# A change to a kernel

A Trainium2 kernel in raw Bass. Each change is traced through the code before it is run; then its result is given, and at the end why.

## The inputs

The reference program's inputs, by name, type and shape:

~~~text
x: float32 [2, 2048, 512]
cond_1024: float32 [2, 512]
itok_BxS_2_50255: int32 [2, 2048]
L0_cond_W: float32 [512, 1024]
L0_cond_b: float32 [512]
L0_cond_alpha: float32 [512]
L1_cond_time_maa_k: float32 [512]
L1_cond_time_maa_r: float32 [512]
L1_cond_w_recept: float32 [512, 512]
L1_cond_w_key: float32 [16, 512, 1024]
L1_cond_w_value: float32 [16, 1024, 512]
L2_cond_W_z: float32 [512, 512]
L2_cond_U_z: float32 [512, 512]
L2_cond_C_z: float32 [512, 512]
L2_cond_b_z: float32 [512]
L2_cond_W_r: float32 [512, 512]
L2_cond_U_r: float32 [512, 512]
L2_cond_C_r: float32 [512, 512]
L2_cond_b_r: float32 [512]
L2_cond_W: float32 [512, 512]
L2_cond_U: float32 [512, 512]
L2_cond_C: float32 [512, 512]
L2_cond_b: float32 [512]
L3_cond_base_layer: float32 [512, 512]
L3_cond_w1: float32 [512, 512]
L3_cond_b1: float32 [512]
L3_cond_w2: float32 [512, 8192]
L3_cond_b2: float32 [8192]
L3_cond_ln_g: float32 [512]
L3_cond_ln_b: float32 [512]
~~~

## The kernel

This version passes the check below. Parts that the changes do not touch are left out, as marked.

~~~python
import concourse.bass as bass
from concourse import mybir
from contextlib import ExitStack
F32 = mybir.dt.float32
BF16 = mybir.dt.bfloat16
I32 = mybir.dt.int32
ALU = mybir.AluOpType
ACT = mybir.ActivationFunctionType
AX_X = mybir.AxisListType.X
P = 128
B = 2
T = 2048
D = 512
NG = 4
KC = D // P
S = KC * B
TC = 256
NCH = T // TC
TOKC = TC * B
# ... lines 20 to 34 stand in the diff
LN_EPS = 1e-5
NPIECE = 2 * D * RANK // D
HASH = 5099 % E
def clear_semaphores(nc, sems):
    with nc.Block() as block:
        @block.vector
        def _(dve):
            for sem in sems:
                dve.sem_clear(sem)
def steps8(t, n):
    return t[:, n * S:(n + 1) * S]
def grouped(t):
    return t.rearrange("p (c b) -> p c b", b=B)
def turned(t):
    return t[:, 0:P].rearrange("p (c r) -> p c r", c=KC)[:, :, 0:B]
def wait_alone(k, engine, sem, value):
    engine.wait_ge(sem, value)
    engine.sem_inc(k.passed, 1)
def matvec(pe, bank, w, h):
    for k in range(KC):
        for j in range(NG):
            last = pe.matmul(bank[32 * j:32 * j + B, 0:P], h[:, k, :], w[:, k, j * P:(j + 1) * P],
# ... lines 57 to 64 left out
def conditioning(nc, k, dram):
    with ExitStack() as ctx:
        sb = lambda n, s, d=F32: ctx.enter_context(nc.sbuf_tensor(n, s, d))
        sem = lambda n: ctx.enter_context(nc.semaphore(n))
# ... lines 69 to 76 left out
        ones = sb("ones", [P, P])
        cen = sb("centred", [P, S])
        sq = sb("squares", [P, S])
# ... lines 80 to 82 left out
        hid = sb("hidden", [P, S])
        loads, loads2, low_loaded = sem("c_loads"), sem("c_base"), sem("c_low")
        w2_in = [sem("c_w2_even"), sem("c_w2_odd")]
        xw_ps, xw_ready = sem("c_xw_ps"), sem("c_xw_ready")
        xw_out = [sem("c_xw_out_even"), sem("c_xw_out_odd")]
        v, pes, acts, lowps, lowuse = sem("c_dve"), sem("c_pe"), sem("c_act"), sem("c_lowps"), sem("c_lowuse")
# ... lines 89 to 91 left out
        def _(sp):
# ... lines 93 to 98 left out
            with sp.Fori(0, NPIECE // 2) as i:
                for s in range(2):
                    sp.wait_ge(xw_ready, 2 * i + s + 1)
                    sp.dma_start(w2[:, s], dram["w2"][:, bass.ds(2 * i + s, 1)].rearrange("p o k n -> p (o k) n")).then_inc(w2_in[s], 16)
# ... lines 103 to 113 left out
        def _(dve):
            n = [0]
            def step(ins):
                n[0] += 1
                ins.then_inc(v, 1)
                dve.wait_ge(v, n[0])
# ... lines 120 to 145 left out
            with dve.Fori(0, NPIECE // 2) as i:
                for s in range(2):
                    dve.wait_ge(xw_ps, 2 * i + s + 3)
                    dve.wait_ge(xw_out[s], 16 * i + 16)
                    dve.tensor_tensor(xw[:, s], bank[6 + s][0:B, :], b2[:, s], ALU.add).then_inc(xw_ready, 1)
            dve.wait_ge(loads2, 16)
            for b in range(B):
                for c in range(KC):
                    dve.wait_ge(lowps, b * KC + c + 1)
                    dve.tensor_tensor(k.layer[:, b, c, :], base[:, c, :], bank[(b * KC + c) % 2][:, :], ALU.add).then_inc(lowuse, 1)
            dve.wait_ge(lowuse, B * KC)
        @block.scalar
        def _(act):
# ... lines 159 to 161 left out
            act.activation(hid[:], hp[:], ACT.Gelu).then_inc(acts, 1)
            act.sem_inc(xw_out[0], 16)
            act.sem_inc(xw_out[1], 16)
            with act.Fori(0, NPIECE // 2) as i:
                for s in range(2):
                    act.wait_ge(xw_ready, 2 * i + s + 3)
                    act.dma_start(dram["xw"][:, bass.ds(2 * i + s, 1), :].rearrange("b o n -> b (o n)"), xw[:, s]).then_inc(xw_out[s], 16)
        @block.tensor
        def _(pe):
            def over_features(out, lhs, rhs):
                for c in range(KC):
                    last = pe.matmul(out, lhs(c), rhs(c), start=(c == 0), stop=(c == KC - 1))
                return last
            pe.sem_inc(xw_ps, 2)
# ... lines 176 to 178 left out
            over_features(bank[0][:, 0:2], lambda c: ones[:], lambda c: cond[:, c, :]).then_inc(pes, 1)
            pe.wait_ge(v, 6)
            over_features(bank[1][:, 0:2], lambda c: ones[:], lambda c: grouped(sq[:])[:, c, :]).then_inc(pes, 1)
            for g in range(3):
                for o in range(KC):
                    last = over_features(bank[2 + g][:, o * B:(o + 1) * B], lambda c: cw[:, g, c, o, :], lambda c: cond[:, c, :])
                last.then_inc(pes, 1)
            pe.wait_ge(v, 14)
            for o in range(KC):
                last = over_features(bank[5][:, o * B:(o + 1) * B], lambda c: w1[:, c, o, :], lambda c: grouped(ae[:])[:, c, :])
            last.then_inc(pes, 1)
            pe.wait_ge(acts, 2)
            with pe.Fori(0, NPIECE // 2) as i:
                for s in range(2):
                    pe.wait_ge(w2_in[s], 32 * i + 32)
                    pe.wait_ge(xw_ready, 2 * i + s + 1)
                    over_features(bank[6 + s][0:B, :], lambda c: grouped(hid[:])[:, c, :], lambda c: w2[:, s, c, :]).then_inc(xw_ps, 1)
# ... lines 196 to 202 left out
def routing(nc, k, dram):
    with ExitStack() as ctx:
        sb = lambda n, s, d=F32: ctx.enter_context(nc.sbuf_tensor(n, s, d))
        sem = lambda n: ctx.enter_context(nc.semaphore(n))
        tok = sb("tok", [P, NT], I32)
        ei = sb("expert_i", [P, NT], I32)
        ef = sb("expert", [P, NT])
        iota_e = sb("iota_e", [P, E], I32)
        iota_n = sb("iota_n", [P, NT], I32)
        iota_ef = sb("iota_ef", [P, E])
        trash = sb("trash", [P, NT])
        hot = sb("one_hot", [P, NT, E])
        tot = sb("totals", [P, NT, E])
        run = [sb("run_a", [P, NT, E]), sb("run_b", [P, NT, E])]
        pos = sb("pos", [P, NT])
# ... lines 218 to 236 stand in the diff
            pool.iota(iota_n[:], pattern=[[P, NT]], base=E * CAP, channel_multiplier=1).then_inc(made, 1)
            pool.memset(upto[:], 1.0).then_inc(made, 1)
            pool.memset(k.ident[:], 0.0).then_inc(made, 1)
            pool.memset(ones[:], 1.0).then_inc(made, 1)
            pool.memset(zeros[:], 0.0).then_inc(made, 1)
            pool.wait_ge(made, 6)
            pool.affine_select(out=upto[:], in_=upto[:], pattern=[[1, P]], compare_op=ALU.is_ge, fill=0.0, base=0, channel_multiplier=-1).then_inc(made, 1)
            pool.affine_select(out=k.ident[:], in_=k.ident[:], pattern=[[-1, P]], compare_op=ALU.not_equal, fill=1.0, base=0, channel_multiplier=1).then_inc(made, 1)
        @block.vector
        def _(dve):
            n = [0]
            def step(ins):
                n[0] += 1
                ins.then_inc(v, 1)
                dve.wait_ge(v, n[0])
            dve.wait_ge(tok_in, 16)
            dve.wait_ge(made, 6)
            step(dve.tensor_scalar(ei[:], tok[:], E - 1, None, ALU.bitwise_and))
            step(dve.tensor_scalar(ei[:], ei[:], HASH, None, ALU.mult))
            step(dve.tensor_scalar(ei[:], ei[:], E - 1, None, ALU.bitwise_and))
            step(dve.tensor_copy(ef[:], ei[:]))
            step(dve.tensor_copy(iota_ef[:], iota_e[:]))
            step(dve.tensor_copy(trash[:], iota_n[:]))
            step(dve.tensor_tensor(hot[:], ef[:].unsqueeze(2).to_broadcast([P, NT, E]), iota_ef[:].unsqueeze(1).to_broadcast([P, NT, E]), ALU.is_equal))
            dve.wait_ge(counted, 1)
            step(dve.tensor_copy(tot[:].rearrange("p n e -> p (n e)"), k.banks[1][:, :]))
            step(dve.tensor_copy(run[0][:], tot[:]))
            a = 0
            d = 1
            while d < NT:
                step(dve.tensor_copy(run[1 - a][:, 0:d], run[a][:, 0:d]))
# ... lines 268 to 280 stand in the diff
            step(dve.tensor_copy(k.put[:], dif[:]))
            step(dve.tensor_scalar(slot[:], slot[:], -float(E * CAP), None, ALU.add))
# ... lines 283 to 288 stand in the diff
            pe.wait_ge(v, 7)
# ... lines 290 to 295 stand in the diff
    tag = k.next_run()
    with ExitStack() as ctx:
        sb = lambda n, s, d=F32: ctx.enter_context(nc.sbuf_tensor(n + tag, s, d))
        sems = []
        def sem(n):
            sems.append(ctx.enter_context(nc.semaphore(n + tag)))
            return sems[-1]
        loads, ready = sem("s_loads"), sem("s_ready")
        if with_l:
            wh = sb("l_wh", [P, KC, D])
            wz = sb("l_wz", [P, KC, KC, P])
            vecs = sb("l_b_alpha", [P, 2, KC])
            leak = sb("leak", [P, S])
# ... lines 309 to 311 left out
            warm = sb("warm", [P, D], BF16)
            tl = sb("l_t", [P, P])
            pl, gl, gx, hl, up = (sb(n, [P, S]) for n in ("l_pre", "l_gate", "l_gate_x", "l_h_leak", "l_update"))
            l_proj, l_projected, l_staged, l_ps, l_pre, l_gate, l_chain, l_h, l_added = (sem("l_" + n) for n in (
                "proj", "projected", "staged", "ps", "pre", "gate", "chain", "h", "added"))
            bl = k.banks[7]
        if with_g:
# ... lines 319 to 323 left out
            pz, pr, ph, gz, gr, gh, rh, zh, keep = (sb(n, [P, S]) for n in (
                "pre_z", "pre_r", "pre_h", "gate_z", "gate_r", "cand", "rh", "z_cand", "keep_h"))
            g_proj, g_projected, g_staged, g_added = (sem("g_" + n) for n in ("proj", "projected", "staged", "added"))
            r_ps, z_ps, h_ps, pre_r, pre_z, pre_h, r_gate, z_gate, cand, rh_ready, g_chain, g_h = (sem("g_" + n) for n in (
# ... lines 328 to 342 left out
        def _(pe):
            pe.wait_ge(loads, n_loads)
            pe.wait_ge(ready, 1)
            with pe.Fori(0, CM) as c:
                if with_l:
                    for o in range(KC):
                        if with_g:
                            pe.wait_ge(g_projected, c * (3 * KC) + KC)
                        for q in range(KC):
                            last = pe.matmul(k.banks[o][:, :], wz[:, q, o, :], chunk_steps(k.A, leaky * CM + c)[:, :, q, :],
                                             start=(q == 0), stop=(q == KC - 1))
                        last.then_inc(l_proj, 1)
                if with_g:
                    for g in range(3):
                        for o in range(KC):
# ... lines 358 to 360 left out
                            for q in range(KC):
                                last = pe.matmul(k.banks[o][:, :], wg[:, g, q, o, :], chunk_steps(k.A, gru * CM + c)[:, :, q, :],
# ... lines 363 to 381 left out
        def _(act):
# ... lines 383 to 386 left out
            with act.Fori(0, CM) as c:
# ... lines 388 to 394 left out
                if with_g:
                    act.wait_ge(g_added, c * (2 * NBLK) + 2)
                    for g in range(3):
                        for o in range(KC):
                            act.wait_ge(g_proj, c * (3 * KC) + g * KC + o + 1)
                            for b in range(B):
                                last = act.activation(xg[:, g].rearrange("p (t c b) -> p t c b", c=KC, b=B)[:, :, o, b],
# ... lines 402 to 424 left out
        def _(pool):
# ... lines 426 to 443 left out
            with pool.Fori(0, CM) as c:
# ... lines 445 to 454 left out
                with pool.Fori(0, NBLK - 1) as i:
                    for half, a, b in halves():
# ... lines 457 to 461 left out
                        if with_g:
                            pool.tensor_copy(g_ring[:, :, a:b], xg[:, :, bass.ds(ahead, HB * S)]).then_inc(g_staged, 1)
# ... lines 464 to 466 left out
        def _(dve):
            if with_l:
# ... lines 469 to 473 left out
                dve.sem_inc(l_h, 1)
            if with_g:
                for t in (bz, br, bh):
                    dve.memset(t[:, 0:P], 0.0)
                dve.sem_inc(g_h, 1)
# ... lines 479 to 485 left out
            def pre_activation(bank, t, x, out, ps, st, chain, links, done):
# ... lines 487 to 489 left out
                dve.tensor_tensor(grouped(out[:]), turned(t), grouped(x), ALU.add).then_inc(done, 1)
            with dve.Fori(0, CM) as c:
                with dve.Fori(0, NBLK) as i:
                    for u in range(U):
                        st = c * TC + i * U + u
                        if with_l:
# ... lines 496 to 498 left out
                            dve.tensor_tensor(hl[:], steps8(k.h_leaky, (u - 1) % U), leak[:], ALU.mult).then_inc(l_chain, 1)
# ... lines 500 to 505 left out
                        if with_l:
                            dve.wait_ge(l_gate, st + 1)
                            dve.tensor_tensor(gx[:], gl[:], steps8(x_ring, u), ALU.mult).then_inc(l_chain, 1)
                            dve.wait_ge(l_chain, 4 * st + 3)
                            dve.tensor_tensor(up[:], gx[:], hl[:], ALU.add).then_inc(l_chain, 1)
                        if with_g:
                            dve.wait_ge(r_gate, st + 1)
                            dve.tensor_tensor(rh[:], gr[:], h, ALU.mult).then_inc(rh_ready, 1)
                            pre_activation(bz, tz, steps8(g_ring[:, Z], u), pz, z_ps, st, g_chain, 5 * st + 2, pre_z)
                            dve.wait_ge(z_gate, st + 1)
                            dve.scalar_tensor_tensor(keep[:], gz[:], -1.0, h, ALU.add, ALU.mult).then_inc(g_chain, 1)
                            pre_activation(bh, th, steps8(g_ring[:, H], u), ph, h_ps, st, g_chain, 5 * st + 4, pre_h)
                            dve.wait_ge(cand, st + 1)
                            dve.tensor_tensor(zh[:], gz[:], gh[:], ALU.mult).then_inc(g_chain, 1)
                            dve.wait_ge(g_chain, 5 * st + 5)
                            if u % HB == 0:
                                dve.wait_ge(g_added, (c * NBLK + i) * 2 + u // HB + 1)
                            dve.tensor_tensor(steps8(k.h_gru, u), zh[:], keep[:], ALU.subtract).then_inc(g_h, 1)
    clear_semaphores(nc, sems)
def experts(nc, k, dram, m):
    tag = k.next_run()
    with ExitStack() as ctx:
        sb = lambda n, s, d=F32: ctx.enter_context(nc.sbuf_tensor(n + tag, s, d))
        sems = []
        def sem(n):
# ... lines 531 to 537 stand in the diff
            "maa_in", "shifted", "mixed", "rows_t", "rows_ready", "idx_ready", "scattered", "rows_free"))
        with ExitStack() as c1:
            dx = c1.enter_context(nc.sbuf_tensor("dx" + tag, [P, TC, KC, B], F32))
            xk = c1.enter_context(nc.sbuf_tensor("xk" + tag, [P, KC, B, TC], F32))
            rows = c1.enter_context(nc.sbuf_tensor("rows" + tag, [P, TPC, D], F32))
            put = [c1.enter_context(nc.sbuf_tensor(f"put{n}" + tag, [P, 1], I32)) for n in range(TPC)]
            block = c1.enter_context(nc.Block())
            @block.sync
            def _(sp):
                sp.dma_start(maa[:], dram["maa"]).then_inc(maa_in, 16)
                for s in range(2):
                    sp.dma_start(key[s][:], dram["w_key"][s]).then_inc(w_in[s], 16)
                    sp.dma_start(val[s][:], dram["w_value"][s]).then_inc(w_in[s], 16)
            @block.vector
            def _(dve):
                dve.wait_ge(maa_in, 16)
                dve.sem_inc(mixed, 1)
                with dve.Fori(0, CM) as c:
                    now = chunk_steps(k.A, m * CM + c)
                    dve.tensor_copy(k.before[:, bass.ds((m * CM + c + 1) * S, S)], k.A[:, bass.ds((m * CM + c + 1) * (TC * S), S)]).then_inc(shifted, 1)
                    minus_previous(dve, dx, k, now, m * CM + c).then_inc(shifted, 1)
                    dve.wait_ge(shifted, 2 * c + 2)
                    dve.wait_ge(rows_t, c * TPC + TPC)
                    for o in range(KC):
                        last = dve.scalar_tensor_tensor(xk[:, o].rearrange("p b t -> p t b"), dx[:, :, o, :], maa[:, 0, o:o + 1],
                                                 now[:, :, o, :], ALU.mult, ALU.add)
                    last.then_inc(mixed, 1)
                    dve.wait_ge(mixed, c + 2)
                    wait_alone(k, dve, rows_free, c + 1)
                    for n in range(TPC):
                        last = dve.tensor_copy(put[n][:], k.put[:, bass.ds((m * CM + c) * TH + (n // TH) * (NT // B) + n % TH, 1)])
                    last.then_inc(idx_ready, 1)
            @block.tensor
            def _(pe):
                pe.sem_inc(rows_t, TPC)
                with pe.Fori(0, CM) as c:
                    pe.wait_ge(mixed, c + 2)
                    for n in range(TPC):
                        pe.wait_ge(rows_ready, c * TPC + n + 1)
                        for o in range(KC):
                            last = pe.transpose(k.banks[n][:, o * P:(o + 1) * P], xk[:, o, n // TH, (n % TH) * P:(n % TH + 1) * P], k.ident[:])
                        last.then_inc(rows_t, 1)
            @block.scalar
            def _(act):
                act.sem_inc(rows_ready, TPC)
                with act.Fori(0, CM) as c:
                    act.wait_ge(rows_free, c + 1)
                    for n in range(TPC):
                        act.wait_ge(rows_t, c * TPC + n + 1 + TPC)
                        act.activation(rows[:, n, :], k.banks[n][:, :], ACT.Copy).then_inc(rows_ready, 1)
            @block.gpsimd
            def _(pool):
                pool.sem_inc(rows_free, 1)
                with pool.Fori(0, CM) as c:
                    pool.wait_ge(idx_ready, c + 1)
                    for n in range(TPC):
                        wait_alone(k, pool, rows_ready, c * TPC + n + 1 + TPC)
                        pool.indirect_dma_start(out=dram["expert_in"][:, :], out_offset=bass.IndirectOffsetOnAxis(ap=put[n][:, 0:1], axis=0),
                                                in_=rows[:, n, :], in_offset=None).then_inc(scattered, 16)
# ... lines 597 to 679 stand in the diff
    with ExitStack() as ctx:
        sb = lambda n, s, d=F32: ctx.enter_context(nc.sbuf_tensor(n + tag, s, d))
        sems = []
        def sem(n):
            sems.append(ctx.enter_context(nc.semaphore(n + tag)))
            return sems[-1]
        maa = sb("maa_again", [P, 2, KC])
        wr = sb("w_recept", [P, KC, KC, P])
        dx = sb("dxr", [P, TC, KC, B])
        xr = sb("xr", [P, KC, TOKC])
        r = sb("recept", [P, KC, TC, B])
        get = [sb(f"get{n}", [P, 1], I32) for n in range(TPC)]
        y = sb("y_rows", [P, TPC, D])
        ry = sb("r_times_y", [P, TPC, KC, P])
        loads, shifted, mixed, r_ps, r_ready, idx_ready, yt_ps, mulled, added = (sem("g_" + n) for n in (
            "loads", "shifted", "mixed", "r_ps", "r_ready", "idx_ready", "yt_ps", "mulled", "added"))
        gathered = [sem(f"g_gathered{n}") for n in range(TPC)]
        block = ctx.enter_context(nc.Block())
        @block.sync
        def _(sp):
            sp.dma_start(maa[:], dram["maa"]).then_inc(loads, 16)
            sp.dma_start(wr[:], dram["w_recept"]).then_inc(loads, 16)
        @block.vector
        def _(dve):
            dve.wait_ge(loads, 32)
            dve.sem_inc(mulled, TPC)
            with dve.Fori(0, CM) as i:
                now = chunk_steps(k.A, m * CM + i)
                wait_alone(k, dve, yt_ps, i * TPC + TPC)
                for n in range(TPC):
                    last = dve.tensor_copy(get[n][:], k.get[:, bass.ds((m * CM + i) * TH + (n // TH) * (NT // B) + n % TH, 1)])
                last.then_inc(idx_ready, 1)
                minus_previous(dve, dx, k, now, m * CM + i).then_inc(shifted, 1)
                dve.wait_ge(shifted, i + 1)
                dve.wait_ge(r_ps, i * KC + KC)
                for o in range(KC):
                    last = dve.scalar_tensor_tensor(xr[:, o].rearrange("p (t b) -> p t b", b=B), dx[:, :, o, :], maa[:, 1, o:o + 1],
                                                    now[:, :, o, :], ALU.mult, ALU.add)
                last.then_inc(mixed, 1)
                dve.wait_ge(r_ready, i * KC + 2 * KC)
                for n in range(TPC):
                    b, h = n // TH, n % TH
                    dve.wait_ge(yt_ps, i * TPC + n + 1 + TPC)
                    dve.tensor_tensor(ry[:, n], r[:, :, h * P:(h + 1) * P, b], k.banks[4 + n][:, :].rearrange("p (c t) -> p c t", c=KC), ALU.mult).then_inc(mulled, 1)
                    dve.wait_ge(mulled, i * TPC + n + 1 + TPC)
                    here = k.A[:, bass.ds(S + (m * CM + i) * (TC * S) + h * (P * S), P * S)].rearrange("p (t c b) -> p c t b", c=KC, b=B)[:, :, :, b]
                    dve.tensor_tensor(here, here, ry[:, n], ALU.add).then_inc(added, 1)
                dve.wait_ge(added, (i + 1) * TPC)
        @block.tensor
        def _(pe):
            pe.wait_ge(loads, 32)
            pe.sem_inc(yt_ps, TPC)
            pe.sem_inc(r_ps, KC)
            with pe.Fori(0, CM) as i:
                pe.wait_ge(mixed, i + 1)
                pe.wait_ge(r_ready, i * KC + KC)
                for o in range(KC):
                    for q in range(KC):
                        last = pe.matmul(k.banks[o][:, :], wr[:, q, o, :], xr[:, q, :], start=(q == 0), stop=(q == KC - 1))
                    last.then_inc(r_ps, 1)
                for n in range(TPC):
                    pe.wait_ge(gathered[n], 16 * i + 16)
                    pe.wait_ge(mulled, i * TPC + n + 1)
                    for o in range(KC):
                        last = pe.transpose(k.banks[4 + n][:, o * P:(o + 1) * P], y[:, n, o * P:(o + 1) * P], k.ident[:])
                    last.then_inc(yt_ps, 1)
        @block.scalar
        def _(act):
            act.sem_inc(r_ready, KC)
            with act.Fori(0, CM) as i:
                act.wait_ge(mulled, i * TPC + TPC)
                for o in range(KC):
                    act.wait_ge(r_ps, i * KC + o + 1 + KC)
                    act.activation(r[:, o].rearrange("p t b -> p (t b)"), k.banks[o][:, :], ACT.Sigmoid).then_inc(r_ready, 1)
        @block.gpsimd
        def _(pool):
            with pool.Fori(0, CM) as i:
                pool.wait_ge(idx_ready, i + 1)
                wait_alone(k, pool, yt_ps, i * TPC + TPC)
                for n in range(TPC):
                    pool.indirect_dma_start(out=y[:, n, :], out_offset=None, in_=dram["expert_out"][:, :],
                                            in_offset=bass.IndirectOffsetOnAxis(ap=get[n][:, 0:1], axis=0)).then_inc(gathered[n], 16)
    clear_semaphores(nc, sems)
def adapted_output(nc, k, dram, out):
    with ExitStack() as ctx:
        sem = lambda n: ctx.enter_context(nc.semaphore(n))
        o_sb = [ctx.enter_context(nc.sbuf_tensor(f"out_sb{s}", [P, TC * S], F32)) for s in range(2)]
        out_ps, out_ready = sem("o_ps"), sem("o_ready")
        stored = [sem("o_stored0"), sem("o_stored1")]
        block = ctx.enter_context(nc.Block())
        @block.tensor
        def _(pe):
            with pe.Fori(0, NCH) as c:
                for o in range(KC):
                    pe.wait_ge(out_ready, c * KC + o + 1)
                    for b in range(B):
                        for q in range(KC):
                            last = pe.matmul(k.banks[o][:, b * TC:(b + 1) * TC], k.layer[:, b, q, o * P:(o + 1) * P],
                                             chunk_steps(k.A, c)[:, :, q, b], start=(q == 0 and b == 0), stop=(q == KC - 1),
                                             skip_group_check=True)
                    last.then_inc(out_ps, 1)
        @block.vector
        def _(dve):
            dve.sem_inc(out_ready, KC)
            dve.sem_inc(stored[0], 16)
            dve.sem_inc(stored[1], 16)
            with dve.Fori(0, NCH // 2) as i:
                for s in range(2):
                    c = 2 * i + s
                    dve.wait_ge(stored[s], 16 * i + 16)
                    for o in range(KC):
                        dve.wait_ge(out_ps, c * KC + o + 1)
                        dve.scalar_tensor_tensor(o_sb[s][:].rearrange("p (t c b) -> p b t c", c=KC, b=B)[:, :, :, o],
                                                 chunk_steps(k.A, c)[:, :, o, :].rearrange("p t b -> p b t"), 2.0,
                                                 k.banks[o][:, :].rearrange("p (b t) -> p b t", b=B), ALU.mult, ALU.add).then_inc(out_ready, 1)
        @block.sync
        def _(sp):
            with sp.Fori(0, NCH // 2) as i:
                for s in range(2):
                    c = 2 * i + s
                    sp.wait_ge(out_ready, c * KC + 2 * KC)
                    sp.dma_start(out[:, bass.ds(c * (TC * S), TC * S)], o_sb[s][:]).then_inc(stored[s], 16)
# ... lines 802 to 808 left out
def cond_resid_program(nc, dram, out):
    dram["xw"] = nc.dram_tensor("adapter_rows", (B, NPIECE, D), F32, kind="Internal").ap()
    dram["expert_in"] = nc.dram_tensor("expert_in", (E * CAP + NTOK, D), F32, kind="Internal").ap()
    dram["expert_out"] = nc.dram_tensor("expert_out", (E * CAP + 1, D), F32, kind="Internal").ap()
    with ExitStack() as ctx:
        k = Kept()
        keep = lambda n, s, d=F32: ctx.enter_context(nc.sbuf_tensor(n, s, d))
        k.A = keep("acts", [P, (T + 1) * S])
        k.layer = keep("layer", [P, B, KC, D])
        k.vg = keep("gru_const", [P, 3, S])
        k.bgru = keep("gru_bias", [P, 3, KC])
        k.ident = keep("ident", [P, P])
        k.h_leaky = keep("h_leaky", [P, U * S])
        k.h_gru = keep("h_gru", [P, U * S])
# ... lines 823 to 828 stand in the diff
        conditioning(nc, k, dram)
        routing(nc, k, dram)
# ... lines 831 to 845 stand in the diff
    import numpy as np
    import concourse.bacc as bacc
    from concourse.bass_utils import run_bass_kernel_spmd
    def features_first(a, *axes):
        a = np.ascontiguousarray(a)
        for ax in sorted((x % a.ndim for x in axes), reverse=True):
            s = a.shape
            a = a.reshape(s[:ax] + (4, 4, 32) + s[ax + 1:])
            a = np.moveaxis(a, ax + 1, ax)
            a = a.reshape(s[:ax] + (4, 128) + s[ax + 1:])
        return a
    def moving(w):
        return np.ascontiguousarray(features_first(w, 0).transpose(1, 0, 2))
    def stationary(w):
        return np.ascontiguousarray(features_first(w, 0, 1).transpose(1, 0, 2, 3))
    def vector(v):
        return features_first(v, 0).T
# ... lines 863 to 869 stand in the diff
    b2 = a["L3_cond_b2"].reshape(2, 4, 4, 32, RANK).transpose(0, 4, 2, 1, 3).reshape(1, NPIECE * D)
    arrays = {
        "x": x.reshape(P, T * S),
        "cond": features_first(a["cond_1024"], 1).transpose(2, 1, 0).reshape(P, S),
        "tok": a["itok_BxS_2_50255"].reshape(NT, P).T,
        "wh": moving(w0[:, :D].T),
        "wz": stationary(w0[:, D:].T),
        "l0v": np.stack([vector(a["L0_cond_b"]), vector(a["L0_cond_alpha"])], 1),
        "maa": np.stack([vector(a["L1_cond_time_maa_k"]), vector(a["L1_cond_time_maa_r"])], 1),
        "w_recept": stationary(a["L1_cond_w_recept"].T),
        "w_key": wk,
        "w_value": wv,
        "ug": np.stack([moving(a["L2_cond_" + n]) for n in ("U_z", "U_r", "U")]),
# ... lines 883 to 885 left out
        "base": stationary(a["L3_cond_base_layer"]).reshape(P, KC, D),
        "w1": stationary(a["L3_cond_w1"]),
        "w2": w2,
        "b2": np.broadcast_to(b2, (B, NPIECE * D)),
# ... lines 890 to 893 left out
    dram = {n[3:]: nc.dram_tensor(n, v.shape, mybir.dt.from_np(v.dtype), kind="ExternalInput").ap() for n, v in arrays.items()}
# ... lines 895 to 898 left out
~~~

## The check

Each version is built for the chip and then run in the instruction-level simulator with its race detector on. The run must end, and the outputs must be finite and agree with the reference within bounds. A version can fail by a data race, a semaphore race, a deadlock, NaN or inf, wrong values, a read of memory that it has not written, or a refusal by the build. The simulator fills memory that was never written with NaN and refuses most reads of bytes that still belong to an earlier tile.

## Change 1, to the kernel above

~~~diff
--- before.py
+++ after.py
@@ -20,15 +20,17 @@
 U = 32
 HB = U // 2
 NBLK = TC // U
-NM = 2
+NM = 4
 CM = NCH // NM
 E = 16
 F = 1024
 FC = F // P
 CAP = B * T // E
-SC = CAP // P
+PASSES = CAP // P
+FH = F // 512
 NTOK = B * T
 NT = NTOK // P
+Q = NT // B // NM
 TPC = TOKC // P
 TH = TC // P
 RANK = 8
@@ -218,19 +220,23 @@
         keep = sb("keep", [P, NT])
         slot = sb("slot", [P, NT])
         dif = sb("dif", [P, NT])
+        rank = sb("rank", [P, NT])
+        late = sb("late", [P, NT])
+        pairs = sb("pairs_f", [1, 2 * NM])
         upto = sb("upto", [P, P])
         ones = sb("r_ones", [P, P])
         zeros = sb("r_zeros", [P, D])
-        tok_in, made, v, counted, zero_out = sem("r_tok"), sem("r_made"), sem("r_dve"), sem("r_counted"), sem("r_zero_out")
+        tok_in, made, v, counted, late_made, late_counted, zero_out = (sem("r_" + n) for n in (
+            "tok", "made", "dve", "counted", "late_made", "late_counted", "zero_out"))
         block = ctx.enter_context(nc.Block())
         @block.sync
         def _(sp):
             sp.dma_start(tok[:], dram["tok"]).then_inc(tok_in, 16)
             sp.wait_ge(made, 6)
-            for n in range(E * SC):
+            for n in range(E * PASSES):
                 sp.dma_start(dram["expert_in"][n * P:(n + 1) * P, :], zeros[:]).then_inc(zero_out, 16)
             sp.dma_start(dram["expert_out"][E * CAP:E * CAP + 1, :], zeros[0:1, :]).then_inc(zero_out, 16)
-            sp.wait_ge(zero_out, 16 * (E * SC + 1))
+            sp.wait_ge(zero_out, 16 * (E * PASSES + 1))
         @block.gpsimd
         def _(pool):
             pool.iota(iota_e[:], pattern=[[1, E]], base=0, channel_multiplier=0).then_inc(made, 1)
@@ -268,13 +274,35 @@
                 step(dve.tensor_tensor(run[1 - a][:, d:NT], run[a][:, d:NT], run[a][:, 0:NT - d], ALU.add))
                 a = 1 - a
                 d *= 2
-            step(dve.tensor_tensor(tot[:], run[a][:], tot[:], ALU.subtract))
-            step(dve.tensor_tensor(tot[:], tot[:], k.banks[0][:, :].rearrange("p (n e) -> p n e", e=E), ALU.add))
-            step(dve.tensor_tensor(tot[:], tot[:], hot[:], ALU.mult))
-            step(dve.tensor_reduce(pos[:], tot[:], AX_X, ALU.add))
+            within = k.banks[0][:, :].rearrange("p (n e) -> p n e", e=E)
+            def place(out, before):
+                step(dve.tensor_tensor(before[:], before[:], within, ALU.add))
+                step(dve.tensor_tensor(before[:], before[:], hot[:], ALU.mult))
+                step(dve.tensor_reduce(out[:], before[:], AX_X, ALU.add))
+            step(dve.tensor_tensor(run[a][:], run[a][:], tot[:], ALU.subtract))
+            place(pos, run[a])
             step(dve.tensor_scalar(keep[:], pos[:], float(CAP), None, ALU.is_le))
-            step(dve.tensor_scalar(slot[:], ef[:], float(CAP), -1.0, ALU.mult, ALU.add))
-            step(dve.tensor_tensor(slot[:], slot[:], pos[:], ALU.add))
+            tiles = lambda t: t[:].rearrange("p (g q) e -> p g q e", q=Q)
+            a = 0
+            d = 1
+            step(dve.tensor_copy(run[0][:], tot[:]))
+            while d < Q:
+                step(dve.tensor_copy(tiles(run[1 - a])[:, :, 0:d], tiles(run[a])[:, :, 0:d]))
+                step(dve.tensor_tensor(tiles(run[1 - a])[:, :, d:Q], tiles(run[a])[:, :, d:Q], tiles(run[a])[:, :, 0:Q - d], ALU.add))
+                a = 1 - a
+                d *= 2
+            for q in range(Q):
+                step(dve.tensor_tensor(tiles(run[1 - a])[:, NM:2 * NM, q], tiles(run[a])[:, NM:2 * NM, q], tiles(run[a])[:, 0:NM, Q - 1], ALU.add))
+            step(dve.tensor_copy(run[1 - a][:, 0:NT // B], run[a][:, 0:NT // B]))
+            a = 1 - a
+            step(dve.tensor_tensor(run[a][:], run[a][:], tot[:], ALU.subtract))
+            place(rank, run[a])
+            step(dve.tensor_scalar(late[:], rank[:], float(P), None, ALU.is_gt))
+            step(dve.tensor_scalar(slot[:], ef[:], float(P), -1.0, ALU.mult, ALU.add))
+            step(dve.tensor_tensor(slot[:], slot[:], rank[:], ALU.add))
+            step(dve.tensor_scalar(dif[:], late[:], float((E - 1) * P), None, ALU.mult))
+            step(dve.tensor_tensor(slot[:], slot[:], dif[:], ALU.add))
+            dve.tensor_tensor(late[:], late[:], keep[:], ALU.mult).then_inc(late_made, 1)
             step(dve.tensor_tensor(dif[:], slot[:], trash[:], ALU.subtract))
             step(dve.tensor_tensor(dif[:], dif[:], keep[:], ALU.mult))
             step(dve.tensor_tensor(dif[:], dif[:], trash[:], ALU.add))
@@ -283,6 +311,13 @@
             step(dve.tensor_tensor(slot[:], slot[:], keep[:], ALU.mult))
             step(dve.tensor_scalar(slot[:], slot[:], float(E * CAP), None, ALU.add))
             step(dve.tensor_copy(k.get[:], slot[:]))
+            dve.wait_ge(late_counted, 1)
+            step(dve.tensor_reduce(pairs[:].rearrange("p (b m) -> p b m", b=B),
+                                   k.banks[2][0:1, 0:NT].rearrange("p (b m q) -> p b m q", b=B, m=NM), AX_X, ALU.add))
+            step(dve.tensor_tensor(pairs[:, 0:NM], pairs[:, 0:NM], pairs[:, NM:2 * NM], ALU.add))
+            step(dve.tensor_scalar(pairs[:, 0:NM], pairs[:, 0:NM], 1.0, None, ALU.min))
+            step(dve.tensor_scalar(pairs[:, 0:NM], pairs[:, 0:NM], float(E // 2), float(E // 2), ALU.mult, ALU.add))
+            step(dve.tensor_copy(k.pairs[:], pairs[:, 0:NM]))
         @block.tensor
         def _(pe):
             pe.wait_ge(made, 8)
@@ -290,6 +325,8 @@
             flat = hot[:].rearrange("p n e -> p (n e)")
             pe.matmul(k.banks[0][:, :], upto[:], flat, start=True, stop=True)
             pe.matmul(k.banks[1][:, :], ones[:], flat, start=True, stop=True).then_inc(counted, 1)
+            pe.wait_ge(late_made, 1)
+            pe.matmul(k.banks[2][:, 0:NT], ones[:], late[:], start=True, stop=True).then_inc(late_counted, 1)
 def recurrences(nc, k, dram, leaky, gru):
     Z, R, H = range(3)
     with_l, with_g = leaky is not None, gru is not None
@@ -531,7 +568,7 @@
             sems.append(ctx.enter_context(nc.semaphore(n + tag)))
             return sems[-1]
         maa = sb("maa", [P, 2, KC])
-        key = [sb(f"w_key{s}", [P, KC, FC, P]) for s in range(2)]
+        key = [sb(f"w_key{s}", [P, KC, F]) for s in range(2)]
         val = [sb(f"w_value{s}", [P, FC, D]) for s in range(2)]
         w_in = [sem(f"m_w_in{s}") for s in range(2)]
         maa_in, shifted, mixed, rows_t, rows_ready, idx_ready, scattered, rows_free = (sem("m_" + n) for n in (
@@ -597,83 +634,95 @@
                     pool.wait_ge(scattered, 16 * TPC * (c + 1))
                     pool.sem_inc(rows_free, 1)
         with ExitStack() as c2:
-            xin = [c2.enter_context(nc.sbuf_tensor(f"xin{s}" + tag, [P, SC, D], F32)) for s in range(2)]
-            xt = c2.enter_context(nc.sbuf_tensor("xt" + tag, [P, KC, CAP], F32))
-            rel = [c2.enter_context(nc.sbuf_tensor(f"relu{s}" + tag, [P, CAP], F32)) for s in range(2)]
-            hid = c2.enter_context(nc.sbuf_tensor("hid" + tag, [P, FC, CAP], F32))
-            yo = c2.enter_context(nc.sbuf_tensor("yo" + tag, [P, SC, D], F32))
+            sb2 = lambda n, s: c2.enter_context(nc.sbuf_tensor(n + tag, s, F32))
+            xin = [sb2(f"xin{s}", [P, D]) for s in range(2)]
+            xt = sb2("xt", [P, KC, P])
+            rel = [sb2(f"relu{h}", [P, 512]) for h in range(FH)]
+            sq = [sb2(f"hidden_rows{h}", [P, 512]) for h in range(FH)]
+            hid = sb2("hidden", [P, FC, P])
+            yo = [sb2(f"yo{s}", [P, D]) for s in range(2)]
             x_in = [sem(f"m_x_in{s}") for s in range(2)]
-            turned_ps, xt_ready, key_ps, rel_ready, hid_ready, val_ps, yo_ready, y_out = (
+            y_out = [sem(f"m_y_out{s}") for s in range(2)]
+            x_ps, xt_ready, key_ps, rel_ready, sq_ready, hid_ps, hid_ready, val_ps, yo_ready = (
                 sem("m_" + n) for n in (
-                    "turned_ps", "xt_ready", "key_ps", "rel_ready", "hid_ready", "val_ps", "yo_ready", "y_out"))
+                    "x_ps", "xt_ready", "key_ps", "rel_ready", "sq_ready", "hid_ps", "hid_ready", "val_ps", "yo_ready"))
             block = c2.enter_context(nc.Block())
+            def pairs_of(engine):
+                return engine.value_load(k.pairs[0:1, bass.ds(m, 1)], min_val=E // 2, max_val=PASSES * E // 2)
+            def slots(name, item):
+                return dram[name][bass.ds(item * P, P), :]
             @block.sync
             def _(sp):
                 for s in range(2):
-                    sp.dma_start(xin[s][:], dram["expert_in"][s * CAP:(s + 1) * CAP, :].rearrange("(s p) d -> p s d", p=P)).then_inc(x_in[s], 16)
-                with sp.Fori(0, E // 2 - 1) as i:
+                    sp.dma_start(xin[s][:], slots("expert_in", s)).then_inc(x_in[s], 16)
+                with sp.Fori(0, pairs_of(sp) - 1) as i:
                     for s in range(2):
-                        sp.wait_ge(val_ps, (2 * i + s + 2) * SC)
-                        nxt = 2 * i + s + 2
-                        sp.dma_start(key[s][:], dram["w_key"][bass.ds(nxt, 1)].rearrange("e p a b c -> (e p) a b c")).then_inc(w_in[s], 16)
-                        sp.dma_start(val[s][:], dram["w_value"][bass.ds(nxt, 1)].rearrange("e p a b -> (e p) a b")).then_inc(w_in[s], 16)
-                        sp.dma_start(xin[s][:], dram["expert_in"][bass.ds(nxt * CAP, CAP), :].rearrange("(s p) d -> p s d", p=P)).then_inc(x_in[s], 16)
+                        item = 2 * i + s + 2
+                        sp.wait_ge(val_ps, 2 * i + s + 1)
+                        sp.dma_start(key[s][:], dram["w_key"][bass.ds(item % E, 1)].rearrange("e p a b -> (e p) a b")).then_inc(w_in[s], 16)
+                        sp.dma_start(val[s][:], dram["w_value"][bass.ds(item % E, 1)].rearrange("e p a b -> (e p) a b")).then_inc(w_in[s], 16)
+                        sp.dma_start(xin[s][:], slots("expert_in", item)).then_inc(x_in[s], 16)
             @block.tensor
             def _(pe):
-                pe.sem_inc(key_ps, FC)
-                pe.sem_inc(val_ps, SC)
-                with pe.Fori(0, E // 2) as i:
+                with pe.Fori(0, pairs_of(pe)) as i:
                     for s in range(2):
-                        e = 2 * i + s
+                        item = 2 * i + s
                         pe.wait_ge(x_in[s], 16 * i + 16)
-                        pe.wait_ge(xt_ready, e * SC + SC)
-                        for h in range(SC):
+                        for o in range(KC):
+                            last = pe.transpose(k.banks[0][:, o * P:(o + 1) * P], xin[s][:, o * P:(o + 1) * P], k.ident[:])
+                        last.then_inc(x_ps, 1)
+                        pe.wait_ge(w_in[s], 32 * i + 32)
+                        pe.wait_ge(xt_ready, item + 1)
+                        for h in range(FH):
+                            pe.wait_ge(rel_ready, item * FH + h + 1)
                             for o in range(KC):
-                                last = pe.transpose(k.banks[h][:, o * P:(o + 1) * P], xin[s][:, h, o * P:(o + 1) * P], k.ident[:])
-                            last.then_inc(turned_ps, 1)
-                        pe.wait_ge(w_in[s], 32 * i + 32)
-                        pe.wait_ge(xt_ready, e * SC + 2 * SC)
+                                last = pe.matmul(k.banks[1 + h][:, :], xt[:, o, :], key[s][:, o, h * 512:(h + 1) * 512], start=(o == 0), stop=(o == KC - 1))
+                            last.then_inc(key_ps, 1)
+                        for h in range(FH):
+                            pe.wait_ge(sq_ready, item * FH + h + 1)
+                            pe.wait_ge(hid_ready, item * FH + h + 1)
+                            for f in range(KC):
+                                last = pe.transpose(k.banks[3 + h][:, f * P:(f + 1) * P], sq[h][:, f * P:(f + 1) * P], k.ident[:])
+                            last.then_inc(hid_ps, 1)
+                        pe.wait_ge(yo_ready, item + 1)
                         for f in range(FC):
-                            pe.wait_ge(rel_ready, e * FC + f + 1)
-                            for o in range(KC):
-                                last = pe.matmul(k.banks[2 + f % 2][:, 0:CAP], key[s][:, o, f, :], xt[:, o, :], start=(o == 0), stop=(o == KC - 1))
-                            last.then_inc(key_ps, 1)
-                        pe.wait_ge(hid_ready, e * FC + FC + 2)
-                        pe.wait_ge(yo_ready, e * SC + SC)
-                        for h in range(SC):
-                            for f in range(FC):
-                                last = pe.matmul(k.banks[4 + h][:, :], hid[:, f, h * P:(h + 1) * P], val[s][:, f, :], start=(f == 0), stop=(f == FC - 1))
-                            last.then_inc(val_ps, 1)
+                            if f % KC == 0:
+                                pe.wait_ge(hid_ready, item * FH + f // KC + 1 + FH)
+                            last = pe.matmul(k.banks[5][:, :], hid[:, f, :], val[s][:, f, :], start=(f == 0), stop=(f == FC - 1))
+                        last.then_inc(val_ps, 1)
             @block.scalar
             def _(act):
-                act.sem_inc(rel_ready, 2)
-                with act.Fori(0, E) as e:
-                    for f in range(FC):
-                        act.wait_ge(key_ps, e * FC + f + 1 + FC)
-                        act.wait_ge(hid_ready, e * FC + f + 1)
-                        act.activation(rel[f % 2][:], k.banks[2 + f % 2][:, 0:CAP], ACT.Relu).then_inc(rel_ready, 1)
-                    act.wait_ge(yo_ready, e * SC + 2 * SC)
-                    act.dma_start(dram["expert_out"][bass.ds(e * CAP, CAP), :].rearrange("(s p) d -> p s d", p=P), yo[:]).then_inc(y_out, 16)
-                act.wait_ge(y_out, 16 * (E + 1))
+                act.sem_inc(rel_ready, FH)
+                with act.Fori(0, pairs_of(act)) as i:
+                    for s in range(2):
+                        item = 2 * i + s
+                        for h in range(FH):
+                            act.wait_ge(key_ps, item * FH + h + 1)
+                            act.activation(rel[h][:], k.banks[1 + h][:, :], ACT.Relu).then_inc(rel_ready, 1)
+                        act.wait_ge(yo_ready, item + 2)
+                        act.dma_start(slots("expert_out", item), yo[s][:]).then_inc(y_out[s], 16)
+                for s in range(2):
+                    act.wait_ge(y_out[s], pairs_of(act) * 16 + 16)
             @block.vector
             def _(dve):
-                dve.sem_inc(xt_ready, SC)
-                dve.sem_inc(hid_ready, 2)
-                dve.sem_inc(yo_ready, SC)
-                dve.sem_inc(y_out, 16)
-                with dve.Fori(0, E) as e:
-                    dve.wait_ge(key_ps, e * FC + FC)
-                    for h in range(SC):
-                        dve.wait_ge(turned_ps, e * SC + h + 1)
-                        dve.tensor_copy(xt[:, :, h * P:(h + 1) * P], k.banks[h][:, :].rearrange("p (c t) -> p c t", c=KC)).then_inc(xt_ready, 1)
-                    dve.wait_ge(val_ps, e * SC + SC)
-                    for f in range(FC):
-                        dve.wait_ge(rel_ready, e * FC + f + 1 + 2)
-                        dve.tensor_tensor(hid[:, f, :], rel[f % 2][:], rel[f % 2][:], ALU.mult).then_inc(hid_ready, 1)
-                    dve.wait_ge(y_out, 16 * e + 16)
-                    for h in range(SC):
-                        dve.wait_ge(val_ps, e * SC + h + 1 + SC)
-                        dve.tensor_copy(yo[:, h, :], k.banks[4 + h][:, :]).then_inc(yo_ready, 1)
+                dve.sem_inc(hid_ready, FH)
+                dve.sem_inc(yo_ready, 1)
+                for s in range(2):
+                    dve.sem_inc(y_out[s], 16)
+                with dve.Fori(0, pairs_of(dve)) as i:
+                    for s in range(2):
+                        item = 2 * i + s
+                        dve.wait_ge(x_ps, item + 1)
+                        dve.tensor_copy(xt[:].rearrange("p c t -> p (c t)"), k.banks[0][:, :]).then_inc(xt_ready, 1)
+                        for h in range(FH):
+                            dve.wait_ge(rel_ready, item * FH + h + 1 + FH)
+                            dve.tensor_tensor(sq[h][:], rel[h][:], rel[h][:], ALU.mult).then_inc(sq_ready, 1)
+                        for h in range(FH):
+                            dve.wait_ge(hid_ps, item * FH + h + 1)
+                            dve.tensor_copy(hid[:, h * KC:(h + 1) * KC].rearrange("p f t -> p (f t)"), k.banks[3 + h][:, :]).then_inc(hid_ready, 1)
+                        dve.wait_ge(y_out[s], 16 * i + 16)
+                        dve.wait_ge(val_ps, item + 1)
+                        dve.tensor_copy(yo[s][:], k.banks[5][:, :]).then_inc(yo_ready, 1)
     clear_semaphores(nc, sems)
 def combine(nc, k, dram, m):
     tag = k.next_run()
@@ -823,6 +872,7 @@
         k.before = keep("before", [P, (NCH + 1) * S])
         k.put = keep("put", [P, NT], I32)
         k.get = keep("get", [P, NT], I32)
+        k.pairs = keep("pairs", [1, NM], I32)
         k.banks = [ctx.enter_context(nc.psum_tensor(f"bank{n}", [P, 512], F32)) for n in range(8)]
         k.passed = ctx.enter_context(nc.semaphore("passed"))
         k.x_loaded = ctx.enter_context(nc.semaphore("x_loaded"))
@@ -831,15 +881,10 @@
         recurrences(nc, k, dram, 0, None)
         experts(nc, k, dram, 0)
         combine(nc, k, dram, 0)
-        if NM == 2:
-            recurrences(nc, k, dram, 1, 0)
-            experts(nc, k, dram, 1)
-            combine(nc, k, dram, 1)
-        else:
-            with nc.Fori(1, NM) as m:
-                recurrences(nc, k, dram, m, m - 1)
-                experts(nc, k, dram, m)
-                combine(nc, k, dram, m)
+        with nc.Fori(1, NM) as m:
+            recurrences(nc, k, dram, m, m - 1)
+            experts(nc, k, dram, m)
+            combine(nc, k, dram, m)
         recurrences(nc, k, dram, None, NM - 1)
         adapted_output(nc, k, dram, out)
 def kernel(**inputs):
@@ -863,7 +908,7 @@
     a = {n: np.asarray(v) for n, v in inputs.items()}
     w0 = a["L0_cond_W"]
     x = features_first(a["x"], 2).transpose(3, 1, 2, 0)
-    wk = features_first(a["L1_cond_w_key"], 1).reshape(E, KC, P, FC, P).transpose(0, 2, 1, 3, 4)
+    wk = features_first(a["L1_cond_w_key"], 1).transpose(0, 2, 1, 3)
     wv = features_first(a["L1_cond_w_value"], 2).reshape(E, FC, P, KC * P).transpose(0, 2, 1, 3)
     w2 = features_first(a["L3_cond_w2"], 0).reshape(KC, P, 2, KC, KC, 32, RANK)
     w2 = w2.transpose(1, 2, 6, 0, 4, 3, 5).reshape(P, NPIECE, KC, D)
~~~

### Trace

1. Hunks in order.
- Constants: `NM = 4`, so `CM` = 8 // 4 = 2. `PASSES` = 256 // 128 = 2, `FH` = 2, and `Q` = 32 // 2 // 4 = 4.
- Routing tensors: `rank`, `late`, `pairs_f`, and the semaphores `late_made` and `late_counted`. `SC` becomes `PASSES` in the zero fill.
- Routing DVE: `pos` now comes from `run[a]`. A second prefix sum per group gives `rank`, and the slot formula, `late` and `k.pairs` are new.
- Routing PE: a matmul into bank 2.
- Experts: `key` is [P, KC, F]. The second block is rewritten as 128-row items over banks 0 to 5, with a loop count read at run time.
- Program: `k.pairs` is added, and `nc.Fori(1, NM)` replaces the unrolled branch. Host: new `wk` layout.

2. First prefix sum. With NT = 32, d runs 1, 2, 4, 8, 16, so five flips give a = 1. `run[1]` minus `tot` is the exclusive sum, and `place(pos, run[a])` adds `within`, masks with `hot` and reduces. Does anything still need the old in-place `tot`? The second sum starts with `tensor_copy(run[0][:], tot[:])` and subtracts `tot` later. `tot` is no longer overwritten, so both see raw counts. Each operation sits in `step`, which waits for its own `v` value.

3. Second prefix sum. Tile n = b*16 + t, and "(g q)" with q = 4 gives g = b*4 + m. d = 1 writes `run[1]`, d = 2 writes `run[0]`, leaving a = 0. The q loop writes `run[1]` groups 4..7 from `run[0]` groups 4..7 plus the last tile of groups 0..3. Tiles 0..15 are copied next, so all 32 tiles of `run[1]` are filled. Then a = 1, `tot` is subtracted, and `rank` is the position inside one (m, expert) over both batches.

4. Slots. Rank 1 of expert e gives e*128, and rank 128 gives e*128 + 127. Rank 129 gives e*128 + 128 + 15*128 = 2048 + e*128, the first row of item 16 + e. Can a kept token have rank above 256? The order inside a group agrees with the global order, so rank ≤ pos ≤ `CAP` = 256 for kept tokens. Others go to `trash` or row E*CAP = 4096, which routing zeroes in `expert_out`. The slot range closes.

5. `late` and bank 2. `dif` is computed from `late` under a completed step, then `tensor_tensor(late, late, keep)` increments `late_made`. PE waits for 1 and multiplies `ones` by `late` into `k.banks[2][:, 0:NT]`. `ones` is ready by `pe.wait_ge(made, 8)`. DVE reads bank 2 only after `late_counted` reaches 1, and no DVE line touches `late` in between. The reduce over q gives [b, m], the two halves are added, `min` with 1 gives 0 or 1, and 8*x + 8 gives 8 or 16. The int32 copy fills all four columns of `k.pairs`. The added `v` steps follow the 7 that PE waits for, so that wait keeps its meaning.

6. Weights. `features_first(w_key, 1)` is (16, 4, 128, 1024), and the transpose gives (E, P, KC, F), which fits `key[s]`. Matmul `xt[:, o, :]` [128 features, 128 rows] by `key[s][:, o, 512 columns]` yields [128, 512], one full bank. Column h*512 + f*128 + p transposes into bank 3 + h, and the copy puts it at `hid[p, h*4 + f, row]`. `wv` still holds row f*128 + p at `val[p, f]`. The hidden index agrees on both sides.

7. Loop counts. PE, ACT and DVE run `pairs_of(engine)` trips, SP one fewer. With 8 pairs, SP's i ends at 6 and its last item is 15. With 16 pairs it ends at 31, whose rows are 31*128 to 4096, inside both DRAM tensors. `item % E` maps 16..31 onto 0..15. Is `k.pairs` written before `value_load`? Routing's last DVE step writes it and waits for `v`, an earlier block. Whether the builder takes `%` and a loaded bound is not shown.

8. PE against DVE, item 0. `x_in[0]` ≥ 16, transposes into bank 0, `x_ps` = 1. DVE copies to `xt`, `xt_ready` = 1. `rel_ready` starts at 2, so waits 1 and 2 pass. Item 1 transposes into bank 0 only after PE had met `xt_ready` 1 in item 0, so DVE's read is over. Item 1, h = 0 needs `rel_ready` 3, which is ACT's item 0 read of bank 1. Item 31, h = 1 needs 64 = 2 + 62, the relus of items 0..30. The banks are guarded.

9. `rel` reuse. ACT waits for `key_ps` before overwriting `rel[h]`; may DVE still be squaring item 0? PE's item 1 key matmul follows `pe.wait_ge(sq_ready, 1)` and 2 in item 0, so `key_ps` 3 carries the DVE completion.

10. `sq`, `hid`, banks 3 to 5. DVE rewrites `sq[h]` in item 1 after meeting `hid_ps` 2 in item 0. Banks 3 + h need `hid_ready` item*2 + h + 1, so 3 at item 1, which with the seed 2 is the item 0 copy of h = 0. The value matmuls need 3 for f = 0 and 4 for f = 4 in item 0. `hid` and `xt` are rewritten only after DVE met the previous item's `val_ps`. Bank 5 needs `yo_ready` item + 1, and the seed 1 makes item 1 wait for the copy of item 0. MATMULs complete in program order by the Trainium skill's tensor engine page, so `val_ps` also covers the earlier reads of `xin` and `key`.

11. DMA. SP waits for `val_ps` 2i + s + 1, which is item 2i + s finished, before refilling slot s. `w_in[s]` is awaited at 32i + 32, both loads together, and `x_in[s]` at 16i + 16, one load. ACT stores `yo[s]` at `yo_ready` item + 2; DVE rewrites it at `y_out[s]` 16i + 16, which for i = 1 is 32, seed plus the first store. Each in-flight store has its own semaphore, as the skill's DMA page asks. The final wait 16*pairs + 16 is the exact total.

12. Cycle of waits? ACT holds at `yo_ready` 2 in item 0, needing `val_ps` 1, needing `hid_ready` 4 and `yo_ready` 1. These need DVE's squares and PE's transposes, which need ACT's two relus, already done. Nothing loops back. The removed PE seeds on `key_ps` and `val_ps` go with new waits that no longer count them: `key_ps` item*2 + h + 1 and `val_ps` item + 1.

13. Slot rows are now shared by all m. `experts(m+1)` scatters over rows whose loads PE consumed in `experts(m)`. `expert_out` rows are rewritten after `combine` has met `gathered[n]`. Stale rows are finite, since routing zeroes rows 0..4095, and no `get` points at them.

14. `nc.Fori` with symbolic m: the removed `else` branch had the same body. Semaphores are cleared per run by `clear_semaphores`. How the recurrences start `h_gru` when `gru` is m - 1 is in lines left out, and no verdict rests on it.

15. Space: the second block takes xin 4 + xt 2 + rel 4 + sq 4 + hid 4 + yo 4 = 22 KiB, against 8 + 4 + 2 + 8 + 4 = 26 KiB before. `key` keeps 16 KiB each.

16. No printed line fails. The riskiest new access is ACT's overwrite of `rel[h]`, closed by `pe.wait_ge(sq_ready, item * FH + h + 1)` ahead of the next `key_ps`. The remaining doubt is the loaded loop bound, `%` and the unseen recurrence start. The forecast is a pass.

Verdict before the run: it passes the check (chance of passing: 73 in 100).

### Result

The version failed with a semaphore race.

~~~text
SemaphoreRace: Pool (I-8686) drains, which waits for semaphore $205 m_scattered_run5 to reach 256, the software DGE's count for the DMAs it queued on it, but the semaphore is at 128 after being decremented or cleared without a dma_reset: on hardware Pool is still waiting (dma_reset the semaphore before clearing it).
~~~

## Why change 1 failed

Another version passed the same check. Against the failing version (the hunks that bear on the fault; 5 others are left out):

~~~diff
--- before.py
+++ after.py
@@ -571,8 +572,8 @@
         key = [sb(f"w_key{s}", [P, KC, F]) for s in range(2)]
         val = [sb(f"w_value{s}", [P, FC, D]) for s in range(2)]
         w_in = [sem(f"m_w_in{s}") for s in range(2)]
-        maa_in, shifted, mixed, rows_t, rows_ready, idx_ready, scattered, rows_free = (sem("m_" + n) for n in (
-            "maa_in", "shifted", "mixed", "rows_t", "rows_ready", "idx_ready", "scattered", "rows_free"))
+        maa_in, shifted, mixed, rows_t, rows_ready, idx_ready, rows_free = (sem("m_" + n) for n in (
+            "maa_in", "shifted", "mixed", "rows_t", "rows_ready", "idx_ready", "rows_free"))
         with ExitStack() as c1:
             dx = c1.enter_context(nc.sbuf_tensor("dx" + tag, [P, TC, KC, B], F32))
             xk = c1.enter_context(nc.sbuf_tensor("xk" + tag, [P, KC, B, TC], F32))
@@ -630,8 +631,8 @@
                     for n in range(TPC):
                         wait_alone(k, pool, rows_ready, c * TPC + n + 1 + TPC)
                         pool.indirect_dma_start(out=dram["expert_in"][:, :], out_offset=bass.IndirectOffsetOnAxis(ap=put[n][:, 0:1], axis=0),
-                                                in_=rows[:, n, :], in_offset=None).then_inc(scattered, 16)
-                    pool.wait_ge(scattered, 16 * TPC * (c + 1))
+                                                in_=rows[:, n, :], in_offset=None).then_inc(k.scattered, 16)
+                    wait_alone(k, pool, k.scattered, 16 * TPC * (m * CM + c + 1))
                     pool.sem_inc(rows_free, 1)
         with ExitStack() as c2:
             sb2 = lambda n, s: c2.enter_context(nc.sbuf_tensor(n + tag, s, F32))
@@ -742,7 +747,6 @@
         ry = sb("r_times_y", [P, TPC, KC, P])
         loads, shifted, mixed, r_ps, r_ready, idx_ready, yt_ps, mulled, added = (sem("g_" + n) for n in (
             "loads", "shifted", "mixed", "r_ps", "r_ready", "idx_ready", "yt_ps", "mulled", "added"))
-        gathered = [sem(f"g_gathered{n}") for n in range(TPC)]
         block = ctx.enter_context(nc.Block())
         @block.sync
         def _(sp):
@@ -787,7 +791,7 @@
                         last = pe.matmul(k.banks[o][:, :], wr[:, q, o, :], xr[:, q, :], start=(q == 0), stop=(q == KC - 1))
                     last.then_inc(r_ps, 1)
                 for n in range(TPC):
-                    pe.wait_ge(gathered[n], 16 * i + 16)
+                    pe.wait_ge(k.gathered[n], 16 * (m * CM + i) + 16)
                     pe.wait_ge(mulled, i * TPC + n + 1)
                     for o in range(KC):
                         last = pe.transpose(k.banks[4 + n][:, o * P:(o + 1) * P], y[:, n, o * P:(o + 1) * P], k.ident[:])
@@ -807,7 +811,7 @@
                 wait_alone(k, pool, yt_ps, i * TPC + TPC)
                 for n in range(TPC):
                     pool.indirect_dma_start(out=y[:, n, :], out_offset=None, in_=dram["expert_out"][:, :],
-                                            in_offset=bass.IndirectOffsetOnAxis(ap=get[n][:, 0:1], axis=0)).then_inc(gathered[n], 16)
+                                            in_offset=bass.IndirectOffsetOnAxis(ap=get[n][:, 0:1], axis=0)).then_inc(k.gathered[n], 16)
     clear_semaphores(nc, sems)
 def adapted_output(nc, k, dram, out):
     with ExitStack() as ctx:
@@ -875,6 +879,8 @@
         k.pairs = keep("pairs", [1, NM], I32)
         k.banks = [ctx.enter_context(nc.psum_tensor(f"bank{n}", [P, 512], F32)) for n in range(8)]
         k.passed = ctx.enter_context(nc.semaphore("passed"))
+        k.scattered = ctx.enter_context(nc.semaphore("scattered"))
+        k.gathered = [ctx.enter_context(nc.semaphore(f"gathered{n}")) for n in range(TPC)]
         k.x_loaded = ctx.enter_context(nc.semaphore("x_loaded"))
         conditioning(nc, k, dram)
         routing(nc, k, dram)
~~~

The change replaces the straight-line call `experts(nc, k, dram, 1)` by `with nc.Fori(1, NM) as m:`, so one emitted body, likely run5, executes for m = 1, 2, 3 on one `scattered` semaphore. Each trip queues CM × TPC = 2 × 4 = 8 indirect DMAs, each with `.then_inc(scattered, 16)`, which makes 128. `clear_semaphores(nc, sems)` then sets the semaphore to 0 with `dve.sem_clear(sem)`. The software DGE's own count is not reset. After the m = 2 scatters that count is 256 while the semaphore is at 128, the two numbers printed. The kernel's own waits, at most 128 per trip, are met; Pool's drain is not.

The deciding rule, `dma_reset` before a clear, comes from the message. Before the change each `experts` call created its own `scattered` under its own tag and its code ran once, so no call queued DMAs on it again after its clear.

The repair moves the count to `k.scattered`, outside `sems`, and waits for `16 * TPC * (m * CM + c + 1)`. `k.gathered` gets the same treatment, since `gathered[n]` would have shown 64 against 32 (not run). This cures the mismatch, as nothing clears those semaphores. By the message a chip's Pool would still be waiting, so a hang is the expected harm (not run on a chip).

The trace in hindsight. Step 14 went wrong. It dismissed the new loop with "the removed `else` branch had the same body" and "Semaphores are cleared per run by `clear_semaphores`". With NM = 2 the version that passed did not build that branch, so its body vouched for nothing, and the clear was taken as a full reset without asking who else counts the increments. The printed code showed Pool's `indirect_dma_start(...).then_inc(scattered, 16)`, a DVE `sem_clear`, and a body repeated for m = 1, 2, 3. The totals 128 per trip and 256 over two trips could be formed from it, though the drain rule itself had to be known. Step 11 followed only the SP and ACT stores and loads, so no step counted the Pool DMAs across trips. Step 16's "No printed line fails" is false for the same reason, and its list of remaining doubts leaves out the clear inside the loop.

Step 13 is also loose: routing zeroes rows 0..4095 of `expert_in` only. In `expert_out` it zeroes just row E*CAP, so finiteness there was not shown. Its other reason, that no `get` points at them, agrees with the slot arithmetic of step 4 and the item count of step 5.

To carry over. When an unrolled body moves into a runtime loop, look for semaphores that Pool's software-DGE DMAs increment and that are cleared each trip: by the message, the DGE's count carries on unless a `dma_reset` comes first.
